# A change to a kernel

A Trainium2 kernel in raw Bass. Each change is traced through the code before it is run; then its result is given, and at the end why.

## The inputs

The reference program's inputs, by name, type and shape:

~~~text
x: float32 [16, 64, 512]
ctx_4096: float32 [16, 64, 512]
pos_BxS2: int32 [16, 64]
mask_BxSxS2_ik0: int32 [16, 64, 64]
L0_attn_w_attn: float32 [512, 1536]
L0_attn_b_attn: float32 [1536]
L0_attn_w_proj: float32 [512, 512]
L0_attn_b_proj: float32 [512]
L0_xattn_Wq: float32 [512, 4096]
L0_xattn_Wk: float32 [512, 1024]
L0_xattn_Wv: float32 [512, 1024]
L0_xattn_Wo: float32 [4096, 512]
L0_ffn_base_W: float32 [512, 512]
L0_ffn_router_W: float32 [8, 512]
L0_ffn_lora_A: float32 [8, 512, 16]
L0_ffn_lora_B: float32 [8, 16, 512]
L1_attn_wq: float32 [4096, 512]
L1_attn_wk: float32 [1024, 512]
L1_attn_wv: float32 [1024, 512]
L1_attn_wo: float32 [512, 4096]
L1_xattn_Wq: float32 [512, 512]
L1_xattn_bq: float32 [512]
L1_xattn_Wk: float32 [512, 512]
L1_xattn_bk: float32 [512]
L1_ffn_gate_q: int32 [1376, 512]
L1_ffn_gate_scale: float32 [1376]
L1_ffn_gate_A: float32 [512, 32]
L1_ffn_gate_B: float32 [32, 1376]
L1_ffn_up_q: int32 [1376, 512]
L1_ffn_up_scale: float32 [1376]
L1_ffn_up_A: float32 [512, 32]
L1_ffn_up_B: float32 [32, 1376]
L1_ffn_down_q: int32 [512, 1376]
L1_ffn_down_scale: float32 [512]
L1_ffn_down_A: float32 [1376, 32]
L1_ffn_down_B: float32 [32, 512]
~~~

## The kernel

This version passes the check below. Parts that the changes do not touch are left out, as marked.

~~~python
import math
from contextlib import ExitStack
import concourse.bass as bass
import numpy as np
from concourse import mybir
F32 = mybir.dt.float32
F32R = mybir.dt.float32r
I32 = mybir.dt.int32
U32 = mybir.dt.uint32
ALU = mybir.AluOpType
ACT = mybir.ActivationFunctionType
AXX = mybir.AxisListType.X
P = 128
B, S, D = 16, 64, 512
TOK = B * S
NT = TOK // P
KC = D // P
HALF = TOK // 2
NH, HD = 32, 128
KVH = 8
GROUP = NH // KVH
NPAIR = KVH // 2
A_HD = D // NH
WINDOW = S + TOK + S
EXPERTS, RANK = 8, 16
INNER, LR_RANK = 1376, 32
NI = -(-INNER // P)
EPS = 1e-5
OFF = -3.0e38
ROPE_ROWS = 512
BLK = 1024
FB = 512
NRAW = 2
def f32(ap):
    return ap.bitcast(F32)
def build_program(nc, io):
    ctx = ExitStack()
    def sb(stack, name, shape, dt=F32):
        return stack.enter_context(nc.sbuf_tensor("sb_" + name, shape, dt))
    def sem(name):
        return ctx.enter_context(nc.semaphore(name))
    xtok = sb(ctx, "xtok", [P, NT, D])
    xT = [sb(ctx, f"xT{i}", [P, KC, TOK], F32R) for i in range(2)]
    ident = sb(ctx, "ident", [P, P])
    zero = sb(ctx, "zero", [P, 1])
    raw = [sb(ctx, f"raw{i}", [P, BLK]) for i in range(NRAW)]
    bankA = [ctx.enter_context(nc.psum_tensor(f"bankA{i}", [P, 512], F32)) for i in range(2)]
    bankT = [ctx.enter_context(nc.psum_tensor(f"bankT{i}", [P, 512], F32)) for i in range(2)]
    bankY = [ctx.enter_context(nc.psum_tensor(f"bankY{i}", [P, 512], F32)) for i in range(2)]
    bankO = ctx.enter_context(nc.psum_tensor("bankO", [P, 2, 512], F32))
    raw_of = {phase: [sem(f"{phase}_raw{i}") for i in range(NRAW)] for phase in "AGCEF"}
    def load_ahead(sp, w_low, blocks, w_raw, sources):
        sp.wait_ge(w_low, blocks)
        for i, (dst, src) in enumerate(sources):
            sp.dma_start(dst, src).then_inc(w_raw[i], 16)
    def group_sources(first):
        return [(raw[i][:], io["w_attn"][first * 10 + i]) for i in range(NRAW)]
    def high_part(dst, src):
        return nc.gpsimd.tensor_tensor(dst, src, zero[0:src.shape[0]].to_broadcast([src.shape[0], src.shape[1]]), ALU.add)
    def product(out, pairs, start=True, stop=True):
        for i, (lhs, rhs) in enumerate(pairs):
            last = nc.tensor.matmul(out, lhs, rhs, start=start and i == 0, stop=stop and i == len(pairs) - 1)
        return last
    def three(lhs, rhs):
        return [(lhs[0], rhs[0]), (lhs[0], rhs[1]), (lhs[1], rhs[0])]
    def window(kt, b, *lead):
# ... lines 67 to 73 stand in the diff
    epsilon = sb(ctx, "ln_epsilon", [P, 1])
    LN_GROUPS = [(0, 4), (4, 6), (6, 8)]
    ln_banks = [bankT[0], bankT[1], bankA[0], bankA[1], bankY[0], bankY[1], bankT[0], bankT[1]]
    EARLY = range(4)
    def ln_roots(act, n, g):
# ... lines 79 to 97 stand in the diff
        nc.vector.bn_stats(stats[:, t, :], xtok[:, t, :]).then_inc(ln_stat, 1)
        dve.wait_ge(ln_stat, n * NT + t + 1)
        nc.vector.bn_aggr(moments[:, t, :], stats[:, t, :]).then_inc(ln_mean, 1)
        g = {5 - early: 0, 6: 1, 7: 2}.get(t)
        if g is not None:
            part = slice(*LN_GROUPS[g])
            dve.wait_ge(ln_sqrt, n * len(LN_GROUPS) + g + 1)
# ... lines 105 to 110 stand in the diff
    def ln_low_parts(dve, n, tiles=range(NT)):
        for t in tiles:
            dve.wait_ge(ln_high, n * NT + t + 1)
            nc.vector.tensor_tensor(xT[1][:, :, t * P:(t + 1) * P], ln_banks[t][:].rearrange("p (k c) -> p k c", k=KC),
                                    f32(xT[0][:, :, t * P:(t + 1) * P]), ALU.subtract).then_inc(ln_low, 1)
    def ln_high_parts(act, n, tiles=range(NT)):
        for t in tiles:
            act.wait_ge(ln_tr, n * NT + t + 1)
            nc.scalar.activation(xT[0][:, :, t * P:(t + 1) * P],
                                 ln_banks[t][:].rearrange("p (k c) -> p k c", k=KC), ACT.Copy).then_inc(ln_high, 1)
    def ln_tensor(pe, n, tiles=range(4, NT)):
        for t in tiles:
            wait_normalised(pe, n, t)
            if t >= 6:
                pe.wait_ge(ln_low, n * NT + t - 5)
            for k in range(KC):
                done = nc.tensor.transpose(ln_banks[t][:, k * P:(k + 1) * P], xtok[:, t, k * P:(k + 1) * P], ident[:])
            done.then_inc(ln_tr, 1)
    raw_small = [raw[0][:, i * FB:(i + 1) * FB] for i in range(NRAW)]
    def store(sp, n):
        for t in range(NT):
            wait_normalised(sp, n, t)
            sp.dma_start(io["out"][:, t, :], xtok[:, t, :]).then_inc(out_done, 16)
        sp.wait_ge(out_done, NT * 16)
    cmem = ExitStack()
    cT = [sb(cmem, f"cT{i}", [P, KC, TOK], F32R) for i in range(2)]
    def softmax_stages(tag):
        return {k: sem(f"{tag}_{k}") for k in ("masked", "max", "sub", "exp", "sum", "inv", "prob")}
    def in_turns(*steps):
        steps = [s for s in steps if s]
        while steps:
            steps = [s for s in steps if next(s, steps) is not steps]
    UNITS = KC * NT
    HEADS = NH // KC
    LAST_CHUNK = UNITS - NT
    AHEAD = 3
    v_raw = [sem(f"A_vraw{k}") for k in range(KC)]; w_raw = raw_of["A"]
    w_high = sem("A_whigh"); w_low = sem("A_wlow"); zeroed = sem("A_zeroed"); v_zero = sem("A_vzero")
    in_xT = [sem(f"A_inxT{k}") for k in range(KC)]; in_high = sem("A_inhigh"); in_low = sem("A_inlow"); in_tok = sem("A_intok")
    clamped = sem("A_clamped"); gathered = sem("A_gathered"); small = sem("A_small"); pbias = sem("A_pbias"); pones = sem("A_pones")
    a_ready = sem("A_aready"); v_early = sem("A_vearly"); v_late = sem("A_vlate"); first = sem("A_first")
    k_moved = sem("A_kmoved"); k_done = sem("A_kdone"); q_done = sem("A_qdone")
    s_ready = sem("A_sready"); st = softmax_stages("A")
    t_ready = sem("A_tready"); pt_done = sem("A_ptdone"); o_ready = sem("A_oready"); o_done = sem("A_odone")
    e_high = sem("A_ehigh"); e_low = sem("A_elow"); o_high = sem("A_ohigh"); o_low = sem("A_olow")
    y_ready = sem("A_yready"); y_done = sem("A_ydone")
    with ExitStack() as mem:
        with ExitStack() as early:
            table_rows = sb(early, "table_rows", [P, NT, 2 * P])
        wqk = [sb(mem, f"Awqk{i}", [P, 2, KC, P], F32R) for i in range(2)]
        wbig = [sb(mem, f"Awbig{i}", [P, KC, D], F32R) for i in range(2)]
        V = sb(mem, "AV", [P, KC, B, P])
        with ExitStack() as early:
            rawx = sb(early, "rawx", [P, KC, TOK])
            rawv = sb(early, "rawv", [P, KC, D])
        kd = [sb(mem, f"Akd{h}", [P, NT, 4, S]) for h in range(2)]
        oS = [[sb(mem, f"AoS{i}{p}", [P, KC, P], F32R) for p in range(2)] for i in range(3)]
        qz = [sb(mem, f"Aqz{h}", [P, KC, 4, S]) for h in range(2)]
        kt = sb(mem, "Akt", [P, KC, 2, S])
        first_o = sb(mem, "AfirstO", [P, NT, P])
        alibi = sb(mem, "Aalibi", [P, KC, D])
        bqk = sb(mem, "Abqk", [P, 2, KC]); bv = sb(mem, "Abv", [P, KC]); ones = sb(mem, "Aones", [96, P], F32R); bp = sb(mem, "Abp", [96, D], F32R)
        pos = sb(mem, "Apos", [P, NT], I32); row = sb(mem, "Arow", [P, NT], U32)
        own = sb(mem, "Aown", [P, 4])
        sc = [sb(mem, f"Asc{i}", [P, HEADS, S]) for i in range(3)]
        bpr = sc[2][:].rearrange("p j k -> p (j k)")
        pt = [sb(mem, f"Apt{i}", [P, D]) for i in range(2)]
        mx = sb(mem, "Amx", [P, 2, HEADS]); sm = sb(mem, "Asm", [P, 2, HEADS]); ri = sb(mem, "Ari", [P, 2, HEADS])
        kqbank = [bankY[0][:], bankY[1][:], bankO[:, 0, :], bankO[:, 1, :]]
        LOW, HIGH = slice(0, S), slice(S, P)
        flat = lambda ws: [w[:].rearrange("p k n -> p (k n)") for w in ws]
        order = [("qk", 0), ("qk", 1)] + [("v", k) for k in range(KC)] + [("c", 0), ("c", 1), ("qk", 2), ("qk", 3), ("c", 2), ("p", 0), ("p", 1)]
        order += [("qk", 4), ("qk", 5), ("c", 3), ("qk", 6), ("qk", 7)]
# ... lines 184 to 199 left out
        def v_drained(engine, t):
            engine.wait_ge(v_late if t >= 4 else v_early, 4 * (t % 4 + 1))
        with nc.Block() as block:
            @block.sync
            def _(sp):
# ... lines 205 to 230 left out
                sp.dma_start(xtok[:], io["x_tok"]).then_inc(in_tok, 16)
# ... lines 232 to 270 left out
            def _(pe):
# ... lines 272 to 312 left out
                def attend(n):
# ... lines 314 to 322 left out
                    elif n >= 2:
# ... lines 324 to 374 left out
            def _(act):
# ... lines 376 to 385 left out
                def keys(c, h):
# ... lines 387 to 390 left out
                    nc.scalar.activation(kt[LOW], src[LOW], ACT.Identity, bias=bqk[LOW, 1, c:c + 1]).then_inc(k_moved, 1)
                    for e in range(2):
                        nc.scalar.activation(kt[HIGH, :, e, :], src[HIGH, :, 1 - e, :], ACT.Identity, bias=bqk[HIGH, 1, c:c + 1]).then_inc(k_moved, 1)
                def keys_by_head(c, h):
# ... lines 395 to 397 left out
                    for j in range(4):
                        nc.scalar.activation(kd[h][:, :, j, :], kt[:].rearrange("p r e s -> p (r e) s"), ACT.Copy, scale=own[:, j:j + 1]).then_inc(k_done, 1)
                def queries(c, h):
# ... lines 401 to 404 left out
                    nc.scalar.activation(qz[h][LOW, :, 0:4:3, :], src[LOW], ACT.Identity, bias=bqk[LOW, 0, c:c + 1]).then_inc(q_done, 1)
                    for e in range(2):
                        nc.scalar.activation(qz[h][HIGH, :, 2 - e, :], src[HIGH, :, e, :], ACT.Identity, bias=bqk[HIGH, 0, c:c + 1]).then_inc(q_done, 1)
# ... lines 408 to 411 left out
                def move(n):
# ... lines 413 to 415 left out
                    if n < LAST_CHUNK:
                        nc.scalar.activation(V[:, c - 1, t, :] if c else first_o[:, t, :], src, ACT.Identity, bias=bv[:, c:c + 1]).then_inc(o_done, 1)
                    else:
                        if t >= 3:
                            act.wait_ge(y_ready, t - 2)
                        nc.scalar.activation(oS[t % 3][0][:, c, :], src, ACT.Identity, bias=bv[:, c:c + 1]).then_inc(o_high, 1)
# ... lines 422 to 427 left out
                def weights_high(x):
# ... lines 429 to 435 left out
                    elif kind == "p" and i == 0:
# ... lines 437 to 453 left out
                for n in range(UNITS):
# ... lines 455 to 460 left out
                    if n == UNITS - 2:
                        ln_roots(act, 0, 0)
# ... lines 463 to 474 left out
                ln_rest(act, 0)
            @block.vector
            def _(dve):
# ... lines 478 to 487 left out
                def front(n):
# ... lines 489 to 492 left out
                    elif n == 2:
                        dve.wait_ge(pbias, 3)
                    nc.vector.scalar_tensor_tensor(s3.rearrange("p j k -> p (j k)"), bankA[n % 2][:], 1.0 / A_HD, alibi[:, n // NT, :], ALU.mult, ALU.add).then_inc(st["masked"], 1)
# ... lines 496 to 501 left out
                def back(n):
                    s3 = sc[n % 3][:]
                    dve.wait_ge(st["exp"], n + 1)
                    nc.vector.tensor_reduce(sm[:, n % 2, :], s3, AXX, ALU.add).then_inc(st["sum"], 1)
# ... lines 506 to 510 left out
                    nc.vector.tensor_tensor(s3, s3, ri[:, n % 2, :].unsqueeze(2).to_broadcast([P, HEADS, S]), ALU.mult).then_inc(st["prob"], 1)
# ... lines 512 to 517 left out
                def low_last(t):
                    dve.wait_ge(o_high, t + 1)
                    nc.vector.scalar_tensor_tensor(oS[t % 3][1][:, KC - 1, :], bankO[:, t % 2, 0:P], bv[:, KC - 1:KC], f32(oS[t % 3][0][:, KC - 1, :]),
                                                   ALU.add, ALU.subtract).then_inc(o_low, 1)
                    dve.wait_ge(o_low, t + 1)
                def residual(t):
                    dve.wait_ge(y_ready, t + 1)
                    nc.vector.tensor_tensor(xtok[:, t, :], xtok[:, t, :], bankY[t % 2][:], ALU.add).then_inc(y_done, 1)
# ... lines 526 to 600 left out
    group_sems = [raw_of["G"], softmax_stages("G")] + [sem("G_" + name) for name in group_names]
    tabled = sem("G_tabled"); flipped = sem("G_flipped"); bounded = sem("G_bounded"); in_bound = sem("G_inbound")
    def grouped_attention(tag, norm, first, source, rope, following):
# ... lines 604 to 606 left out
        with ExitStack() as mem:
            with ExitStack() as early:
                sb(early, f"{tag}rows", [P, NT, 2 * P])
                mask = sb(early, f"{tag}mask", [P, NT, P], I32); hidden = sb(early, f"{tag}hidden", [P, NT, P])
# ... lines 611 to 616 left out
            V = sb(mem, f"{tag}V", [P, NT, 2 * HD])
# ... lines 618 to 647 left out
            def run(engine, start, turn):
                start(Part(first, START, START_BLOCKS))
                with engine.Fori(first, final) as it:
                    turn(Part(it, TURN, TURN_BLOCKS))
                turn(Part(final, LAST, LAST_BLOCKS))
            with nc.Block() as block:
# ... lines 654 to 680 left out
                def _(pe):
# ... lines 682 to 684 left out
                    def flip(*tiles):
                        for t in tiles:
# ... lines 687 to 691 left out
                    def wait_drained(part, x):
# ... lines 693 to 695 left out
                        elif kind == "V":
# ... lines 697 to 699 left out
                    def take(part, x):
# ... lines 701 to 703 left out
                        elif part.order is not START:
# ... lines 705 to 708 left out
                    def project(part, x):
                        bank, (kind, n) = take(part, x), x
                        if part.order is START and not (rope and kind in "KV"):
                            tiles = {"V": max(2 * n + 2, 4), "K": NT // 2 * (n % 2 + 1), "Q": NT // 2 * (n // 4 + 1), "S": NT // 2}[kind]
                            pe.wait_ge(ln_low, norm * NT + tiles)
# ... lines 714 to 720 left out
                        elif kind == "Q":
# ... lines 722 to 725 left out
                        elif kind == "V":
# ... lines 727 to 765 left out
                    def start(part):
                        if rope:
                            pe.wait_ge(gathered, 16 * NT)
                        for x in START:
                            if rope and x == ("V", 0):
                                pe.wait_ge(ln_low, norm * NT + 4)
# ... lines 772 to 774 left out
                    def turn(part):
                        for u in range(SLOTS):
# ... lines 777 to 786 left out
                            elif not rope and u % NT >= 2:
# ... lines 788 to 811 left out
                def _(act):
# ... lines 813 to 828 left out
                    def exp(part, u):
                        act.wait_ge(st["sub"], part.unit(u) + 1)
                        flat = sc[u % 4][:].rearrange("p a b k -> p (a b k)")
                        nc.scalar.activation(flat, flat, ACT.Exp, scale=HD ** -0.5).then_inc(st["exp"], 1)
                    def weights_high(part, name):
# ... lines 834 to 838 left out
                        elif name in ("o1", "o3"):
# ... lines 840 to 845 left out
                    def start(part):
                        for x in START:
                            if x[0] == "V":
                                values(part, x[1])
                            elif x[0] == "S":
# ... lines 851 to 855 left out
                    def turn(part):
                        for u in range(SLOTS):
# ... lines 858 to 878 left out
                            elif units:
# ... lines 880 to 882 left out
                            if part.final and u == SLOTS - 1:
                                ln_roots(act, norm + 1, 0)
# ... lines 885 to 890 left out
                            if part.final and u == SLOTS - 1:
                                ln_rest(act, norm + 1)
                    run(act, start, turn)
                @block.vector
                def _(dve):
# ... lines 896 to 900 left out
                    if rope:
                        def to_table(*tiles):
                            for t in tiles:
# ... lines 904 to 906 left out
                        nc.vector.tensor_scalar(hidden[:], mask[:], 0, -1.0e9 * HD ** 0.5, ALU.is_equal, ALU.mult).then_inc(bounded, 1)
                        to_table(2, 3)
                        nc.vector.tensor_scalar(bound[:], mask[:], 0, -OFF, ALU.not_equal, ALU.mult).then_inc(bounded, 1)
                        to_table(4, 5)
                        dve.wait_ge(bounded, 2)
                        nc.vector.tensor_tensor(bound[:], bound[:], hidden[:], ALU.add).then_inc(bounded, 1)
# ... lines 913 to 915 left out
                    def rotate(part, *banks):
                        for x in banks:
# ... lines 918 to 920 left out
                            nc.vector.tensor_tensor(to, bankA[part.buffer(x)][:].rearrange("p (b s) -> p b s", s=S),
                                                    table[:, 0, half].rearrange("p (b s) -> p b s", s=S), ALU.mult).then_inc(roped, 1)
                            nc.vector.tensor_tensor(b[:], b[:], table[:, 1, half], ALU.mult).then_inc(turned, 1)
# ... lines 924 to 926 left out
                            nc.vector.tensor_tensor(to, to, b[:].rearrange("p (b s) -> p b s", s=S), ALU.add).then_inc(qk_done, 1)
# ... lines 928 to 940 left out
                    def back(part, u):
                        s4 = sc[u % 4][:].rearrange("p a b k -> p (a b) k")
                        dve.wait_ge(st["exp"], part.unit(u) + 1)
                        nc.vector.tensor_reduce(sm[:, u % 2, :], s4, AXX, ALU.add).then_inc(st["sum"], 1)
# ... lines 945 to 949 left out
                        nc.vector.tensor_tensor(s4, s4, ri[:, u % 2, :].unsqueeze(2).to_broadcast([P, 4, S]), ALU.mult).then_inc(st["prob"], 1)
                    def residual(part, u):
                        t = u % NT
                        dve.wait_ge(y_ready, part.unit(u) + 1)
                        nc.vector.tensor_tensor(xtok[:, t, :], xtok[:, t, :], bankY[u % 2][:], ALU.add).then_inc(y_done, 1)
# ... lines 955 to 970 left out
                    def turn(part):
                        for u in range(SLOTS):
# ... lines 973 to 986 left out
                            elif units:
# ... lines 988 to 1014 left out
    w_raw = raw_of["C"]; w_high = sem("C_whigh"); w_low = sem("C_wlow")
    small = sem("C_small"); a_ready = sem("C_aready"); a_done = sem("C_adone"); route = sem("C_route"); route_exp = sem("C_rexp")
    t_ready = sem("C_tready"); m_high = sem("C_mhigh"); m_low = sem("C_mlow"); y_ready = sem("C_yready"); y_done = sem("C_ydone")
    ER = EXPERTS * RANK
    with ExitStack() as mem:
        war = [sb(mem, f"Cwar{i}", [P, KC, 256], F32R) for i in range(2)]
        wb = [sb(mem, f"Cwb{i}", [P, KC, D], F32R) for i in range(2)]
        wup = [sb(mem, f"Cwup{i}", [P, D], F32R) for i in range(2)]
        mid = sb(mem, "Cmid", [P, NT, ER]); lg = sb(mem, "Clg", [P, NT, EXPERTS])
        earlier = sb(mem, "Cearlier", [P, EXPERTS, EXPERTS])
        top = sb(mem, "Ctop", [P, NT]); pr = sb(mem, "Cpr", [P, NT, EXPERTS]); gate = sb(mem, "Cgate", [P, NT, EXPERTS])
        above = sb(mem, "Cabove", [P, NT, EXPERTS, EXPERTS]); ties = sb(mem, "Cties", [P, NT, EXPERTS, EXPERTS])
        mT = [sb(mem, f"CmT{i}", [P, TOK], F32R) for i in range(2)]
        ybank = [bankY[0][:], bankY[1][:], bankO[:, 0, :], bankO[:, 1, :]]
        flat = lambda pair: [w[:].rearrange("p k n -> p (k n)") for w in pair]
        blocks = [(io["war"], P, BLK, flat(war))]
        blocks += [(io["wb"][:, i * BLK:(i + 1) * BLK], P, BLK, [w[:, i * BLK:(i + 1) * BLK] for w in flat(wb)]) for i in range(2)]
        blocks += [(io["wup"], P, D, [w[:] for w in wup])]
        with nc.Block() as block:
            @block.sync
            def _(sp):
                sp.dma_start(earlier[:], io["earlier"]).then_inc(small, 16)
                block_loader(sp, blocks, raw, w_raw, w_low)
                load_ahead(sp, w_low, len(blocks), raw_of["G"], group_sources(NPAIR))
            @block.gpsimd
            def _(pool):
                for n, (_, rows, cols, dst) in enumerate(blocks):
                    split_block(pool, n, rows, cols, dst, raw, w_raw, w_high, w_low)
            @block.tensor
            def _(pe):
                tok = lambda t: slice(t * P, (t + 1) * P)
                ln_tensor(pe, 1)
                pe.wait_ge(w_low, 1)
                for t in range(NT):
                    pe.wait_ge(ln_low, NT + max(t + 1, 4))
                    if t >= 2:
                        pe.wait_ge(a_done, 2 * (t - 1))
                    product(bankA[t % 2][:, 0:256], [x for k in range(KC) for x in three([s[:, k, tok(t)] for s in xT], [w[:, k, :] for w in war])]).then_inc(a_ready, 1)
                def dense(t):
                    if t >= 4:
                        pe.wait_ge(y_done, t - 3)
                    product(ybank[t % 4], [x for k in range(KC) for x in three([s[:, k, tok(t)] for s in xT], [w[:, k, :] for w in wb])], stop=False)
                def experts(t):
                    product(ybank[t % 4], three([m[:, tok(t)] for m in mT], [w[:] for w in wup]), start=False).then_inc(y_ready, 1)
                pe.wait_ge(w_low, 3)
                for t in range(4):
                    dense(t)
                pe.wait_ge(w_low, 4)
                pe.wait_ge(route, 15)
                for t in range(NT):
                    done = nc.tensor.transpose(bankT[t // 4][:, t % 4 * P:(t % 4 + 1) * P], mid[:, t, :], ident[:])
                    if t % 4 == 3:
                        done.then_inc(t_ready, 1)
                pe.wait_ge(m_low, 1)
                experts(0)
                experts(1)
                for t in range(4, NT):
                    dense(t)
                    if t == 6:
                        pe.wait_ge(m_low, 2)
                    experts(t - 2)
                experts(NT - 2)
                experts(NT - 1)
                ln_tensor(pe, 2, EARLY)
            @block.scalar
            def _(act):
                ln_high_parts(act, 1)
                for t in range(NT):
                    act.wait_ge(a_ready, t + 1)
                    nc.scalar.activation(mid[:, t, :], bankA[t % 2][:, 0:ER], ACT.Copy).then_inc(a_done, 1)
                    nc.scalar.activation(lg[:, t, :], bankA[t % 2][:, ER:ER + EXPERTS], ACT.Copy).then_inc(a_done, 1)
                act.wait_ge(route, 2)
                nc.scalar.activation(pr[:].rearrange("p t e -> p (t e)"), pr[:].rearrange("p t e -> p (t e)"), ACT.Exp).then_inc(route_exp, 1)
                for h in range(2):
                    act.wait_ge(t_ready, h + 1)
                    nc.scalar.activation(mT[0][:, h * HALF:(h + 1) * HALF], bankT[h][:], ACT.Copy).then_inc(m_high, 1)
                ln_roots(act, 2, 0)
                ln_rest(act, 2)
            def add(dve, t):
                dve.wait_ge(y_ready, t + 1)
                nc.vector.tensor_tensor(xtok[:, t, :], xtok[:, t, :], ybank[t % 4], ALU.add).then_inc(y_done, 1)
                dve.wait_ge(y_done, t + 1)
                ln_follow(dve, 2, t, early=1)
            @block.vector
            def _(dve):
                ln_low_parts(dve, 1)
                wide = lambda v: v[:].unsqueeze(2).to_broadcast([P, NT, EXPERTS])
                pairs = [P, NT, EXPERTS, EXPERTS]
                steps = [0]
                def step(ins):
                    ins.then_inc(route, 1)
                    steps[0] += 1
                    dve.wait_ge(route, steps[0])
                dve.wait_ge(a_done, 2 * NT)
                dve.wait_ge(small, 16)
                step(nc.vector.tensor_reduce(top[:], lg[:], AXX, ALU.max))
                nc.vector.tensor_tensor(pr[:], lg[:], wide(top), ALU.subtract).then_inc(route, 1)
                steps[0] += 1
                dve.wait_ge(route_exp, 1)
                step(nc.vector.tensor_reduce(top[:], pr[:], AXX, ALU.add))
                step(nc.vector.reciprocal(top[:], top[:]))
                step(nc.vector.tensor_tensor(pr[:], pr[:], wide(top), ALU.mult))
                other, own = pr[:].unsqueeze(2).to_broadcast(pairs), pr[:].unsqueeze(3).to_broadcast(pairs)
                step(nc.vector.tensor_tensor(above[:], other, own, ALU.is_gt))
                step(nc.vector.tensor_tensor(ties[:], other, own, ALU.is_equal))
                step(nc.vector.tensor_tensor(ties[:].rearrange("p t a b -> p t (a b)"), ties[:].rearrange("p t a b -> p t (a b)"),
                                             earlier[:].rearrange("p a b -> p (a b)").unsqueeze(1).to_broadcast([P, NT, EXPERTS * EXPERTS]), ALU.mult))
                step(nc.vector.tensor_tensor(above[:], above[:], ties[:], ALU.add))
                step(nc.vector.tensor_reduce(gate[:].rearrange("p t e -> p (t e)"), above[:].rearrange("p t a b -> p (t a) b"), AXX, ALU.add))
                step(nc.vector.scalar_tensor_tensor(gate[:], gate[:], 2.0, pr[:], ALU.is_lt, ALU.mult))
                step(nc.vector.tensor_reduce(top[:], gate[:], AXX, ALU.add))
                step(nc.vector.reciprocal(top[:], top[:]))
                step(nc.vector.scalar_tensor_tensor(gate[:], gate[:], 2.0, wide(top), ALU.mult, ALU.mult))
                nc.vector.tensor_tensor(mid[:].rearrange("p t (e r) -> p t e r", e=EXPERTS), mid[:].rearrange("p t (e r) -> p t e r", e=EXPERTS),
                                        gate[:].unsqueeze(3).to_broadcast([P, NT, EXPERTS, RANK]), ALU.mult).then_inc(route, 1)
                for h in range(2):
                    dve.wait_ge(m_high, h + 1)
                    nc.vector.tensor_tensor(mT[1][:, h * HALF:(h + 1) * HALF], bankT[h][:], f32(mT[0][:, h * HALF:(h + 1) * HALF]), ALU.subtract).then_inc(m_low, 1)
                for t in range(NT):
                    add(dve, t)
    grouped_attention("D", 2, NPAIR, xT, False, (raw_of["E"], [(raw[i][:], io["wk2"][:, i * BLK:(i + 1) * BLK]) for i in range(NRAW)]))
    w_raw = raw_of["E"]; w_high = sem("E_whigh"); w_low = sem("E_wlow")
    small = sem("E_small"); a_ready = sem("E_aready"); q_done = sem("E_qdone"); s_ready = sem("E_sready"); st = softmax_stages("E")
    t_ready = sem("E_tready"); p_high = sem("E_phigh"); p_low = sem("E_plow"); y_ready = sem("E_yready"); y_done = sem("E_ydone")
    with ExitStack() as mem:
        w2 = [[sb(mem, f"Ew{a}{i}", [P, KC, KC, P], F32R) for i in range(2)] for a in range(2)]
        ft = [sb(mem, f"Eft{i}", [P, NT, D], F32R) for i in range(2)]
        qk = [sb(mem, f"Eqk{a}", [P, KC, TOK]) for a in range(2)]
        bias = sb(mem, "Ebias", [P, 2, KC]); same = sb(mem, "Esame", [P, P])
        sc = [sb(mem, f"Esc{i}", [P, 2, P]) for i in range(4)]
        pT = [sb(mem, f"EpT{i}", [P, NT, P], F32R) for i in range(2)]
        mx = sb(mem, "Emx", [P, 4, 2]); sm = sb(mem, "Esm", [P, 4, 2])
        PIECES = [(a, m, h) for h in range(2) for a in (1, 0) for m in range(KC)]
        blocks = []
        for a, name in ((1, "wk2"), (0, "wq2")):
            fl = [w[:].rearrange("p m k n -> p (m k n)") for w in w2[a]]
            blocks += [(io[name][:, i * BLK:(i + 1) * BLK], P, BLK, [f[:, i * BLK:(i + 1) * BLK] for f in fl]) for i in range(2)]
        blocks += [(io["ctx_tok"][:, i * BLK:(i + 1) * BLK], P, BLK, [f[:].rearrange("p t n -> p (t n)")[:, i * BLK:(i + 1) * BLK] for f in ft]) for i in range(4)]
        with nc.Block() as block:
            @block.sync
            def _(sp):
                sp.dma_start(bias[:], io["bias2"]).then_inc(small, 16)
                sp.dma_start(same[:], io["same"]).then_inc(small, 16)
                block_loader(sp, blocks, raw, w_raw, w_low)
                load_ahead(sp, w_low, len(blocks), raw_of["F"], [(raw_small[0][:, 0:KC * 2 * LR_RANK], io["a_gu"]), (raw_small[1], io["q_gu"][0, 0].bitcast(F32))])
            @block.gpsimd
            def _(pool):
                for n, (_, rows, cols, dst) in enumerate(blocks):
                    split_block(pool, n, rows, cols, dst, raw, w_raw, w_high, w_low)
            @block.tensor
            def _(pe):
                def pieces(*numbers):
                    for n in numbers:
                        a, m, h = PIECES[n]
                        if h == 0 and m % 2 == 0:
                            pe.wait_ge(w_low, 2 * (1 - a) + m // 2 + 1)
                        if n < 2:
                            pe.wait_ge(ln_low, 3 * NT + 3 + n)
                        if a == 0:
                            pe.wait_ge(ln_low, 3 * NT + NT // 2 * (h + 1))
# ... lines 1175 to 1177 left out
                        product(bankA[n % 2][:], [x for k in range(KC) for x in three([w[:, m, k, :] for w in w2[a]], [s[:, k, cols] for s in (xT, cT)[a]])]).then_inc(a_ready, 1)
                def scores(u):
                    pe.wait_ge(q_done, 8 * (u // 2 + 1))
                    if u >= 2:
                        pe.wait_ge(st["masked"], u - 1)
                    for j in range(2):
                        tok = slice((2 * u + j) * P, (2 * u + j + 1) * P)
                        done = product(bankO[:, u % 2, j * P:(j + 1) * P], [(qk[0][:, m, tok], qk[1][:, m, tok]) for m in range(KC)])
                    done.then_inc(s_ready, 1)
                def flip(u):
                    pe.wait_ge(st["prob"], u + 1)
                    if u >= 2:
                        pe.wait_ge(p_low, u - 1)
                    for j in range(2):
                        done = nc.tensor.transpose(bankT[u % 2][:, j * P:(j + 1) * P], sc[u][:, j, :], ident[:])
                    done.then_inc(t_ready, 1)
                def attend(*tiles):
                    for t in tiles:
                        if t == 0:
                            pe.wait_ge(w_low, 8)
                        pe.wait_ge(p_low, t // 2 + 1)
                        if t >= 2:
                            pe.wait_ge(y_done, t - 1)
                        product(bankY[t % 2][:], three([p[:, t, :] for p in pT], [f[:, t, :] for f in ft])).then_inc(y_ready, 1)
                ln_tensor(pe, 3)
                pieces(0, 1, 2, 3, 4, 5, 6, 7, 8)
                scores(0)
                pieces(9)
                scores(1)
                pieces(10)
                flip(0)
                pieces(11)
                flip(1)
                pieces(12)
                attend(0, 1)
                pieces(13)
                attend(2)
                pieces(14, 15)
                attend(3)
                scores(2)
                scores(3)
                flip(2)
                attend(4)
                flip(3)
                attend(5, 6, 7)
                ln_tensor(pe, 4, EARLY)
            @block.scalar
            def _(act):
                def pieces(*numbers):
                    for n in numbers:
                        a, m, h = PIECES[n]
                        act.wait_ge(a_ready, n + 1)
                        nc.scalar.activation(qk[a][:, m, h * HALF:(h + 1) * HALF], bankA[n % 2][:], ACT.Identity, bias=bias[:, a, m:m + 1]).then_inc(q_done, 1)
                def exp(u):
                    act.wait_ge(st["sub"], u + 1)
                    for j in range(2):
                        done = nc.scalar.activation(sc[u][:, j, :], sc[u][:, j, :], ACT.Exp, bias=mx[:, u, j:j + 1], scale=D ** -0.5, accum_out=sm[:, u, j:j + 1])
                    done.then_inc(st["exp"], 1)
                def high(u):
                    act.wait_ge(t_ready, u + 1)
                    nc.scalar.activation(pT[0][:, 2 * u:2 * u + 2, :].rearrange("p t k -> p (t k)"), bankT[u % 2][:, 0:2 * P], ACT.Copy).then_inc(p_high, 1)
                ln_high_parts(act, 3)
                act.wait_ge(small, 32)
                pieces(0, 1, 2, 3, 4, 5, 6, 7, 8)
                exp(0)
                pieces(9)
                exp(1)
                pieces(10)
                high(0)
                pieces(11)
                high(1)
                pieces(12, 13, 14, 15)
                exp(2)
                high(2)
# ... lines 1252 to 1258 stand in the diff
                    dve.wait_ge(s_ready, u + 1)
                    nc.vector.tensor_tensor(sc[u][:], bankO[:, u % 2, 0:2 * P].rearrange("p (t k) -> p t k", t=2), same[:].unsqueeze(1).to_broadcast([P, 2, P]), ALU.min).then_inc(st["masked"], 1)
                    dve.wait_ge(st["masked"], u + 1)
                    nc.vector.tensor_reduce(mx[:, u, :], sc[u][:], AXX, ALU.max).then_inc(st["max"], 1)
                    dve.wait_ge(st["max"], u + 1)
                    nc.vector.tensor_scalar(mx[:, u, :], mx[:, u, :], -D ** -0.5, None, ALU.mult).then_inc(st["sub"], 1)
                def back(u):
                    dve.wait_ge(st["exp"], u + 1)
                    nc.vector.reciprocal(sm[:, u, :], sm[:, u, :]).then_inc(st["inv"], 1)
                    dve.wait_ge(st["inv"], u + 1)
                    nc.vector.tensor_tensor(sc[u][:], sc[u][:], sm[:, u, :].unsqueeze(2).to_broadcast([P, 2, P]), ALU.mult).then_inc(st["prob"], 1)
                def low(u):
                    dve.wait_ge(p_high, u + 1)
                    part = [p[:, 2 * u:2 * u + 2, :].rearrange("p t k -> p (t k)") for p in pT]
                    nc.vector.tensor_tensor(part[1], bankT[u % 2][:, 0:2 * P], f32(part[0]), ALU.subtract).then_inc(p_low, 1)
                def residual(*tiles):
                    for t in tiles:
                        dve.wait_ge(y_ready, t + 1)
                        nc.vector.tensor_tensor(xtok[:, t, :], xtok[:, t, :], bankY[t % 2][:], ALU.add).then_inc(y_done, 1)
                        dve.wait_ge(y_done, t + 1)
                        ln_follow(dve, 4, t, early=1)
                ln_low_parts(dve, 3)
                dve.wait_ge(small, 32)
                front(0)
                back(0)
                front(1)
                back(1)
                low(0)
                low(1)
                residual(0, 1, 2, 3)
                front(2)
                back(2)
                front(3)
                low(2)
                back(3)
                residual(4)
                low(3)
                residual(5, 6, 7)
    cmem.close()
    ZERO, STEP, LR = 7.5, 0.005, 0.02
    w_raw = raw_of["F"]; w_high = sem("F_whigh"); w_low = sem("F_wlow")
    small = sem("F_small"); lr_ready = sem("F_lrready"); lr_high = sem("F_lrhigh"); lr_low = sem("F_lrlow")
    gu_ready = sem("F_guready"); scaled = sem("F_scaled"); g_sum = sem("F_gsum"); u_sum = sem("F_usum"); act_done = sem("F_act")
    d_moved = sem("F_dmoved"); d_sum = sem("F_dsum"); h_done = sem("F_h"); h_high = sem("F_hhigh"); h_low = sem("F_hlow"); d_ready = sem("F_dready")
    y_ready = sem("F_yready"); y_scaled = sem("F_yscaled"); y_sum = sem("F_ysum"); y_done = sem("F_ydone")
    NU = NI * 2
    with ExitStack() as mem:
        wgu = [[sb(mem, f"Fwgu{i}{a}", [P, KC, P], F32R) for a in range(2)] for i in range(2)]
        wd = sb(mem, "Fwd", [P, NI, D], F32R)
        a_gu = [sb(mem, f"Fagu{i}", [P, KC, 2 * LR_RANK], F32R) for i in range(2)]
        b_gu = sb(mem, "Fbgu", [3 * LR_RANK, NI, 2, P], F32R)
        a_d = sb(mem, "Fad", [P, NI, 2, LR_RANK], F32R)
        b_d = sb(mem, "Fbd", [3 * LR_RANK, D], F32R)
        stack = [sb(mem, f"Fstack{i}", [3 * LR_RANK, TOK], F32R) for i in range(2)]
        hT = [sb(mem, f"FhT{i}", [P, NI, TOK], F32R) for i in range(2)]
        gs = [raw[1][:, i * HALF:(i + 1) * HALF] for i in range(2)]
        us = [sb(mem, f"Fus{i}", [P, HALF]) for i in range(2)]
        scale = sb(mem, "Fscale", [P, 2, NI]); dscale = sb(mem, "Fdscale", [P, D])
        bgu_flat = b_gu[:].rearrange("p i a n -> p (i a n)")
        blocks = [(io["a_gu"], P, KC * 2 * LR_RANK, "split", [w[:].rearrange("p k n -> p (k n)") for w in a_gu], None)]
        chunk_at = []
        for i in range(NI):
            for a in range(2):
                blocks.append((io["q_gu"][i, a].bitcast(F32), P, FB, "levels", wgu[i % 2][a][:].rearrange("p k n -> p (k n)"), i))
            if i % 2 == 0:
                cols = slice(i * 2 * P, min(i + 2, NI) * 2 * P)
                blocks.append((io["b_gu"][:, cols], 3 * LR_RANK, cols.stop - cols.start, "stack", bgu_flat[:, cols], None))
            chunk_at.append(len(blocks))
        first_d = len(blocks)
        blocks.append((io["a_d"], P, NI * LR_RANK, "pairs", [a_d[:, :, i, :] for i in range(2)], None))
        blocks.append((io["b_d"], 3 * LR_RANK, D, "stack", b_d[:], None))
        blocks += [(io["q_d"][i].bitcast(F32), P, FB, "levels", wd[:, i, :], None) for i in range(NI)]
        sets = [(bankA[0][:], bankA[1][:], bankY[0][:], bankY[1][:]), (bankT[0][:], bankT[1][:], bankO[:, 0, :], bankO[:, 1, :])]
        with nc.Block() as block:
            @block.sync
            def _(sp):
                sp.dma_start(scale[:], io["gu_scale"]).then_inc(small, 16)
# ... lines 1336 to 1339 left out
            def _(pool):
                for n, (_, rows, cols, kind, dst, i) in enumerate(blocks):
# ... lines 1342 to 1344 left out
                    elif kind == "pairs":
                        wide = src.rearrange("p (k n) -> p k n", n=LR_RANK)
                        pool.wait_ge(w_raw[n % 2], 16 * (n // 2 + 1))
                        nc.gpsimd.tensor_tensor(dst[0], wide, zero[:].unsqueeze(2).to_broadcast([P, NI, LR_RANK]), ALU.add).then_inc(w_high, 1)
                        pool.wait_ge(w_high, n + 1)
                        nc.gpsimd.tensor_tensor(dst[1], wide, f32(dst[0]), ALU.subtract).then_inc(w_low, 1)
                    elif kind == "stack":
# ... lines 1352 to 1357 left out
                    else:
# ... lines 1359 to 1361 left out
                        nc.gpsimd.tensor_scalar(dst, src.bitcast(I32), -ZERO, 1.0, ALU.add, ALU.mult).then_inc(w_low, 1)
                        pool.sem_inc(w_high, 1)
            @block.tensor
            def _(pe):
                ln_tensor(pe, 4)
                pe.wait_ge(w_low, 1)
                for h in range(2):
                    cols = slice(h * HALF, (h + 1) * HALF)
                    pe.wait_ge(ln_low, 4 * NT + NT // 2 * (h + 1))
# ... lines 1371 to 1408 left out
            def _(act):
                ln_high_parts(act, 4)
                act.wait_ge(small, 34)
                for h in range(2):
                    cols = slice(h * HALF, (h + 1) * HALF)
                    act.wait_ge(lr_ready, h + 1)
                    for dst, src in ((stack[0][R0, cols], R0), (stack[0][R2, cols], R0), (stack[1][R1, cols], R1), (stack[1][R2, cols], R1)):
                        nc.scalar.activation(dst, bankO[src, h, :], ACT.Copy, scale=LR).then_inc(lr_high, 1)
                for n in range(NU):
# ... lines 1418 to 1421 left out
                    nc.scalar.activation(gs[h], sets[h][0], ACT.Copy, scale=scale[:, 0, i:i + 1]).then_inc(scaled, 1)
# ... lines 1423 to 1430 left out
                for h in range(2):
                    cols = slice(h * HALF, (h + 1) * HALF)
                    act.wait_ge(d_ready, h + 1)
                    nc.scalar.activation(us[h][R0, :], bankA[h][R1, :], ACT.Copy, scale=LR).then_inc(d_moved, 1)
# ... lines 1435 to 1439 left out
                ln_roots(act, 5, 0)
                ln_rest(act, 5)
            @block.vector
            def _(dve):
                ln_low_parts(dve, 4)
                dve.wait_ge(small, 32)
                nc.vector.tensor_scalar(scale[:], scale[:], STEP, None, ALU.mult).then_inc(small, 1)
                nc.vector.tensor_scalar(dscale[:], dscale[:], STEP, None, ALU.mult).then_inc(small, 1)
                dve.wait_ge(small, 34)
                for h in range(2):
                    cols = slice(h * HALF, (h + 1) * HALF)
                    dve.wait_ge(lr_high, 4 * h + 4)
                    nc.vector.scalar_tensor_tensor(stack[0][R1, cols], bankO[R0, h, :], LR, f32(stack[0][R0, cols]), ALU.mult, ALU.subtract).then_inc(lr_low, 1)
                    nc.vector.scalar_tensor_tensor(stack[1][R0, cols], bankO[R1, h, :], LR, f32(stack[1][R1, cols]), ALU.mult, ALU.subtract).then_inc(lr_low, 1)
                for n in range(NU):
                    i, h = n // 2, n % 2
                    dve.wait_ge(scaled, 2 * n + 1)
                    nc.vector.tensor_tensor(gs[h], gs[h], sets[h][2], ALU.add).then_inc(g_sum, 1)
                    dve.wait_ge(scaled, 2 * n + 2)
                    nc.vector.scalar_tensor_tensor(us[h][:], sets[h][1], scale[:, 1, i:i + 1], us[h][:], ALU.mult, ALU.add).then_inc(u_sum, 1)
                    dve.wait_ge(u_sum, n + 1)
                    dve.wait_ge(act_done, n + 1)
                    nc.vector.tensor_tensor(us[h][:], us[h][:], gs[h], ALU.mult).then_inc(h_done, 1)
# ... lines 1463 to 1465 left out
                for h in range(2):
                    cols = slice(h * HALF, (h + 1) * HALF)
                    dve.wait_ge(d_moved, h + 1)
                    nc.vector.scalar_tensor_tensor(us[h][R0, :], bankA[h][R0, :], LR, us[h][R0, :], ALU.mult, ALU.add).then_inc(d_sum, 1)
# ... lines 1470 to 1473 left out
                for t in range(NT):
                    dve.wait_ge(y_ready, t + 1)
                    nc.vector.tensor_tensor(gs[t % 2], bankY[t % 2][:], dscale[:], ALU.mult).then_inc(y_scaled, 1)
                    dve.wait_ge(y_scaled, t + 1)
                    nc.vector.tensor_tensor(gs[t % 2], gs[t % 2], bankT[t % 2][:], ALU.add).then_inc(y_sum, 1)
                    dve.wait_ge(y_sum, t + 1)
                    nc.vector.tensor_tensor(xtok[:, t, :], xtok[:, t, :], gs[t % 2], ALU.add).then_inc(y_done, 1)
# ... lines 1481 to 1483 left out
def layouts(i):
# ... lines 1485 to 1502 left out
    bias = np.where(rel[None] <= 0, slopes[:, None, None] * rel[None].astype(np.float32), np.float32(OFF)).astype(np.float32)
    local = np.arange(4)[None, None] + 4 * (np.arange(2)[:, None, None] != np.arange(2)[None, :, None])
    heads = 8 * np.arange(KC)[None, :, None, None] + local[:, None]
    a["alibi"] = bias[heads].transpose(0, 4, 1, 2, 3, 5).reshape(P, KC, D)
# ... lines 1507 to 1567 left out
~~~

## The check

Each version is built for the chip and then run in the instruction-level simulator with its race detector on. The run must end, and the outputs must be finite and agree with the reference within bounds. A version can fail by a data race, a semaphore race, a deadlock, NaN or inf, wrong values, a read of memory that it has not written, or a refusal by the build. The simulator fills memory that was never written with NaN and refuses most reads of bytes that still belong to an earlier tile.

## Change 1, to the kernel above

~~~diff
--- before.py
+++ after.py
@@ -67,7 +67,7 @@
         at = S + b * S - (S if b % 2 == 0 else 0)
         return kt[(*lead, slice(at, at + P))]
     ln_stat = sem("ln_stat"); ln_mean = sem("ln_mean"); ln_sqrt = sem("ln_sqrt"); ln_rstd = sem("ln_rstd"); ln_offset = sem("ln_offset")
-    ln_norm = sem("ln_norm"); ln_last = sem("ln_last"); ln_tr = sem("ln_tr"); ln_high = sem("ln_high"); ln_low = sem("ln_low"); out_done = sem("out_done")
+    ln_norm = sem("ln_norm"); ln_last = sem("ln_last"); ln_mid = sem("ln_mid"); ln_tr = sem("ln_tr"); ln_high = sem("ln_high"); ln_low = sem("ln_low"); out_done = sem("out_done")
     stats = sb(ctx, "ln_stats", [P, NT, 6])
     moments = sb(ctx, "ln_moments", [P, NT, 2])
     rstd = sb(ctx, "ln_rstd", [P, NT]); offset = sb(ctx, "ln_offset", [P, NT])
@@ -79,19 +79,26 @@
         first, end = LN_GROUPS[g]
         act.wait_ge(ln_mean, n * NT + end)
         nc.scalar.activation(rstd[:, first:end], moments[:, first:end, 1], ACT.Sqrt, bias=epsilon[:]).then_inc(ln_sqrt, 1)
-    def ln_scale(act, n, g):
-        act.wait_ge(ln_offset, n * len(LN_GROUPS) + g + 1)
-        for t in range(LN_GROUPS[g][0], min(LN_GROUPS[g][1], NT - 1)):
-            nc.scalar.activation(xtok[:, t, :], xtok[:, t, :], ACT.Identity, bias=offset[:, t:t + 1], scale=rstd[:, t:t + 1]).then_inc(ln_norm, 1)
-    def ln_rest(act, n):
-        ln_scale(act, n, 0)
-        ln_roots(act, n, 1)
-        ln_scale(act, n, 1)
+    def ln_scale(act, n, tiles, groups):
+        act.wait_ge(ln_offset, n * len(LN_GROUPS) + groups)
+        for t in tiles:
+            nc.scalar.activation(xtok[:, t, :], xtok[:, t, :], ACT.Identity, bias=offset[:, t:t + 1], scale=rstd[:, t:t + 1]).then_inc(ln_mid if t == 4 else ln_norm, 1)
+    def ln_rest(act, n, early=0):
+        if early:
+            ln_scale(act, n, range(4), 1)
+            ln_roots(act, n, 1)
+            ln_scale(act, n, (4, 5), 2)
+        else:
+            ln_roots(act, n, 1)
+            ln_scale(act, n, range(4), 1)
+            ln_scale(act, n, (5,), 2)
         ln_roots(act, n, 2)
-        ln_scale(act, n, 2)
+        ln_scale(act, n, (6,), 3)
     def wait_normalised(engine, n, t):
-        if t < NT - 1:
-            engine.wait_ge(ln_norm, n * (NT - 1) + t + 1)
+        if t == 4:
+            engine.wait_ge(ln_mid, n + 1)
+        elif t < NT - 1:
+            engine.wait_ge(ln_norm, n * (NT - 2) + t + (t < 4))
         else:
             engine.wait_ge(ln_last, n + 1)
     def ln_follow(dve, n, t, early=0):
@@ -105,6 +112,9 @@
             nc.vector.reciprocal(rstd[:, part], rstd[:, part]).then_inc(ln_rstd, 1)
             dve.wait_ge(ln_rstd, n * len(LN_GROUPS) + g + 1)
             nc.vector.scalar_tensor_tensor(offset[:, part], moments[:, part, 0], -1.0, rstd[:, part], ALU.mult, ALU.mult).then_inc(ln_offset, 1)
+        if g == 1 and not early:
+            dve.wait_ge(ln_offset, n * len(LN_GROUPS) + 2)
+            nc.vector.tensor_scalar(xtok[:, 4, :], xtok[:, 4, :], rstd[:, 4:5], offset[:, 4:5], ALU.mult, ALU.add).then_inc(ln_mid, 1)
         if t == NT - 1:
             dve.wait_ge(ln_offset, (n + 1) * len(LN_GROUPS))
             nc.vector.tensor_scalar(xtok[:, t, :], xtok[:, t, :], rstd[:, t:t + 1], offset[:, t:t + 1], ALU.mult, ALU.add).then_inc(ln_last, 1)
@@ -1252,7 +1262,7 @@
                 exp(3)
                 high(3)
                 ln_roots(act, 4, 0)
-                ln_rest(act, 4)
+                ln_rest(act, 4, early=1)
             @block.vector
             def _(dve):
                 def front(u):
~~~

### Trace

1. The diff, hunk by hunk.
 - Hunk 1 adds the semaphore `ln_mid`.
 - Hunk 2 gives `ln_scale` an explicit tile list and a group count. It sends the increment of tile 4 to `ln_mid`, and splits `ln_rest` on a new argument `early`, default 0. `wait_normalised` waits on `ln_mid` at `n + 1` for t == 4 and recounts `ln_norm` with NT - 2 = 6 per norm.
 - Hunk 3 adds to `ln_follow` a Vector `tensor_scalar` on `xtok[:, 4, :]` under `if g == 1 and not early`, incrementing `ln_mid`.
 - Hunk 4 changes the Scalar call of phase E to `ln_rest(act, 4, early=1)`.

2. The `ln_norm` counts. In the early branch Scalar scales 0, 1, 2, 3, then 4 and 5, then 6. Tile 4 goes to `ln_mid`, so `ln_norm` rises by 6. In the other branch it scales 0 to 3, 5, 6, again 6. The wait is 6n + t + (t < 4). For n = 0: t = 0 gives 1, t = 3 gives 4, t = 5 gives 5, t = 6 gives 6. For n = 4, t = 6 gives 30, which is 5 norms of 6. The numbers agree with the issue order in both branches, and one engine makes all these increments.

3. Does the moved `ln_roots(act, n, 1)` block, now that it stands before the scaling of tiles 0 to 3? It waits for `ln_mean` at 8n + 6. With early = 0, Vector handles group 0 at t = 5, and `bn_aggr(...).then_inc(ln_mean, 1)` for t = 5 is issued ahead of its wait on `ln_sqrt`. That wait is met by `ln_roots(act, n, 0)`, which needs only 8n + 4. With early = 1, Vector waits at t = 4 for the group 0 root, which Scalar issues first; Vector then finishes group 0 without Scalar and reaches t = 5. No cycle arises here. The root writes `rstd[:, 4:6]`, while Vector works on `rstd[:, 0:4]`, so the bytes are disjoint.

4. The new Vector instruction. It is placed where g == 1, which is t == 6. It waits `ln_offset` at 3n + 2. Increments for groups 0 and 1 have been issued by Vector itself, so the wait is reachable, and it covers the write of `offset[:, 4:5]`. The reciprocal of `rstd[:, 4:5]` is covered by the `ln_rstd` wait before it. The statistics of tile 4 were read by `bn_stats`, whose completion is covered by the `ln_stat` wait. Operands are fp32 in SBUF with two `[P, 1]` pointer scalars of the same dtype, the form that tile 7 already has. This closes.

5. Which norms get tile 4 normalised, and by whom? The pairing of Vector's `early` with Scalar's `early` decides it:
 - Both 0: Vector scales tile 4 and increments `ln_mid`; Scalar skips it.
 - Both 1: Scalar's `(4, 5)` list scales it; Vector skips.
 - Vector 1, Scalar 0: neither.
 - Vector 0, Scalar 1: both.

6. The call sites. Phase E: `ln_follow(dve, 4, t, early=1)` with `ln_rest(act, 4, early=1)`, matched. Phase C: `add` calls `ln_follow(dve, 2, t, early=1)`, and its Scalar stream ends with `ln_roots(act, 2, 0)` and `ln_rest(act, 2)`, which no hunk touches. There `early` takes the default 0. For n = 2 this is the third case of step 5.

7. Phase C by hand. Scalar: root group 0, root group 1, tiles 0 to 3 onto `ln_norm`, tile 5, root group 2, tile 6. Vector: at t = 4, g = 0; at t = 6, g = 1, and `not early` is False, so the `tensor_scalar` is not emitted; at t = 7, g = 2 and tile 7 onto `ln_last`. Tile 4 of `xtok` keeps the unnormalised residual and `ln_mid` does not move. Block C itself still ends: its Tensor stream closes with `ln_tensor(pe, 2, EARLY)`, tiles 0 to 3 only, which wait on `ln_norm` at 13 to 16, all supplied.

8. Who needs `ln_mid` for n = 2? `grouped_attention("D", 2, ...)` has norm = 2. Its Tensor stream waits for `ln_low` at up to 2 * 8 + 8 before its products. `ln_low` for tile 4 follows `ln_high`, which follows `ln_tr`, and `ln_tr` comes from `ln_tensor`, whose `wait_normalised(pe, 2, 4)` is `ln_mid >= 3`. The exact line of the `ln_tensor` call in the grouped phase is left out, but no other printed helper raises `ln_tr`.

9. The value reachable at that point. n = 0 and n = 1 give at most one increment each if their calls match; their `ln_follow` calls are left out. That makes 2 against a wait for 3. The next possible source is n = 3, issued by Vector after phase D's `residual`, which waits `y_ready` from Tensor. Tensor is stopped at tile 4. Could a left-out mismatch make up the missing count? The Scalar calls for n = 0, 1 and 3 are printed as `ln_rest(act, 0)` and `ln_rest(act, norm + 1)`, both early = 0, so Scalar never touches tile 4 there and Vector gives one increment at most. No surplus can exist.

10. A cross-check at the end: `store` waits through `wait_normalised(sp, 5, 4)` for `ln_mid >= 6`. Six norms with n = 2 missing give at most 5, so even without phase D's stop the final store would hang.

11. Could another kind of fault come earlier? `ln_mid` has Vector and Scalar as incrementers, but Scalar's only comes at n = 4, past the stop. Readers of tile 4 for n = 0 and 1 wait on Vector's own increment, and the next Vector residual on tile 4 follows the Tensor product chain and sits on the same engine as the scaling. Nothing printed gives an earlier race, and the unnormalised tile is never consumed because the wait holds it back.

12. Weighing. The missing increment of `ln_mid` at norm 2 holds on every schedule: Tensor should stop in phase D waiting for 3 with the semaphore at 2, and Scalar and Vector then wait behind it. The forecast is a deadlock.

Verdict before the run: it deadlocks (chance of passing: 2 in 100).

### Result

The version deadlocked.

~~~text
DeadlockException: Deadlock detected!
simulate(): machine quiescent with 37 timeline(s) still parked — deadlock:
  core 0 I-11947: parked on SemWait { wait: SyncWait { sync_type: semaphore, id: 175, ant_name: Some("G_w_low"), wait_mode: sem_ge_reg, wait_value: None, wait_reg: Some("SP_tmp_6576") }, receive_overhead_ns: 0 }
  core 0 I-6686: parked on SemWait { wait: SyncWait { sync_type: semaphore, id: 117, ant_name: Some("ln_mid"), wait_mode: sem_ge_imm, wait_value: Some(3), wait_reg: None }, receive_overhead_ns: 29 }
  core 0 I-8466: parked on SemWait { wait: SyncWait { sync_type: semaphore, id: 118, ant_name: Some("ln_tr"), wait_mode: sem_ge_imm, wait_value: Some(21), wait_reg: None }, receive_overhead_ns: 8 }
[cut]
~~~

## Trying a fix

Steps 6 to 9 found this fault. `ln_mid` at 3 is n = 2, t = 4; `ln_tr` at 21 is 2 * 8 + 4 + 1. A repair must supply one scaling of tile 4; the Scalar list matches Vector's `early=1`. No other printed pair mismatches.

~~~diff
--- before.py
+++ after.py
@@ -1100,5 +1100,5 @@
                     nc.scalar.activation(mT[0][:, h * HALF:(h + 1) * HALF], bankT[h][:], ACT.Copy).then_inc(m_high, 1)
                 ln_roots(act, 2, 0)
-                ln_rest(act, 2)
+                ln_rest(act, 2, early=1)
             def add(dve, t):
                 dve.wait_ge(y_ready, t + 1)
~~~

Phase C now scales tile 4 on Scalar after `ln_offset` reaches 8, bringing `ln_mid` to 3, in the order phase E uses. `ln_norm` still gains 6, and no space is added. Vector's next increment for n = 3 follows Tensor's use of tile 4. The remaining risk lies in the left-out `ln_follow` calls for n = 0, 1, 3 and 5: an early one would leave the same gap. That is judged unlikely. Chance of passing: 88 in 100.

The patched version passed the check.

The pass confirms that one scaling of tile 4 at norm 2, with its increment, was all that was missing; the patched version was not run on a chip. The patch cures the fault. In phase C it gives the scaling of tile 4 back to Scalar, as before the change and as in phase E; the change as first run emitted no scaling of that tile there at all. Dropping `early=1` from Vector's call there could also restore the pairing, but no run tested it. The forecast's doubt about the left-out `ln_follow` calls rested on unseen lines, and the pass removes it.

## Why change 1 failed

The rule comes from the code: tile 4 of each norm needs exactly one scaler, which raises `ln_mid`, so the `early` of Vector and the `early` of Scalar must agree in every norm. Before the change Scalar scaled tile 4 whatever Vector's `early` was, so the differing calls were harmless. A chip would hang too, since no instruction that can still run raises the semaphore; the Trainium skill's page "Debugging Trainium Hangs" lists unsatisfiable semaphore waits as a usual cause.

The trace in hindsight. The forecast was right, and the deciding steps 5 to 9 hold. Step 5 set out the four pairings, step 6 found the untouched call, and steps 7 to 9 carried it to the wait that the message prints. The counts hold when recounted: 6 `ln_norm` increments per norm, EARLY waits of 13 to 16, and a final store wait of 6 against at most 5. Step 8 inferred the `ln_tensor` call of the grouped phase, whose line is left out, and the two waits in the message agree with it. Step 9 allowed one increment each for norms 0 and 1 on unseen `ln_follow` calls. The patched version, which alters norm 2 alone, passes, and this supports it.

To carry over. When a change divides a piece of work and its semaphore increment between two engines by a flag passed at separate call sites, pair every call site of the two helpers per round and check that exactly one side does the work.
